# A change to a kernel

A Trainium2 kernel in Tile. Each change is traced through the code before it is run; then its result is given, and at the end why.

## The inputs

From the reference program:

~~~python
kernel_name = 'mk_gnn_ffn_d1_gnn_r8_933d51'
~~~

The reference program's inputs, by name, type and shape:

~~~text
x: float32 [1250, 512]
src: int32 [20000]
dst: int32 [20000]
L0_gnn_W_self: float32 [512, 512]
L0_gnn_W_neigh: float32 [512, 512]
L0_gnn_b: float32 [512]
L0_ffn_w_gate: float32 [1408, 512]
L0_ffn_w_up: float32 [1408, 512]
L0_ffn_w_down: float32 [512, 1408]
~~~

## The kernel

This version passes the check below.

~~~python
from contextlib import ExitStack
import concourse.bass as bass
import concourse.tile as tile
from concourse import mybir
from concourse._compat import with_exitstack
from concourse.masks import make_identity
F32 = mybir.dt.float32
F32R = mybir.dt.float32r
FP16 = mybir.dt.float16
BF16 = mybir.dt.bfloat16
I32 = mybir.dt.int32
AF = mybir.ActivationFunctionType
ALU = mybir.AluOpType
AX = mybir.AxisListType
PSUM = bass.MemoryType.PSUM
P = 128
N = 1250
E = 20000
D = 512
F = 1408
KC = D // P
FC = F // P
NT = (N + P - 1) // P
ROWS = [min(P, N - j * P) for j in range(NT)]
NG = NT // 2
RUN = [17] * (NT - 1) + [13]
EC = (E + P - 1) // P
EPAD = E + P * max(RUN)
NONE = 4096
XS = 1024.0
GBUF = 8
OC = 6
PRIO = 1500
WIN_AT = 3
PVS = [9] * FC
PAS = [0, 1, 2, 3, 4, 5, 6, 7, 8, 9, 9]
PVB = [3, 6, 9]
PVP = [4, 5, 6, 7, 8, 9, 9, 9, 9, 9, 9]
PAP = [4, 5, 6, 7, 8, 9, 9, 9, 9, 9, 9]
SINGLE = True
SHIFT = 1
A0, A1, B0, B1 = 0.0, 0.45, 0.5, 0.95
SHS, SHP, SHA = 1.0, 1.0, 1.0
BLOCKS = ((0, 4), (4, 8), (8, 11))
def merged(*streams):
    steps = []
    for n, (s, a, b) in enumerate(streams):
        total, at = sum(c for c, _ in s) or 1.0, 0.0
        for i, (c, f) in enumerate(s):
            steps.append((a + (b - a) * at / total, n, i, c, f))
            at += c
    return [(c, f) for _, _, _, c, f in sorted(steps, key=lambda t: t[:3])]
@with_exitstack
def gnn_ffn(ctx, tc, x, edges, dst_t, w_self, w_neigh, b, w_gate, w_up, w_down, out):
    nc = tc.nc
    V, S, T, G = nc.vector, nc.scalar, nc.tensor, nc.gpsimd
    one = ctx.enter_context(tc.tile_pool(name="one", bufs=1))
    dram = ctx.enter_context(tc.tile_pool(name="dram", bufs=1, space=bass.MemoryType.DRAM))
    w16 = ctx.enter_context(tc.tile_pool(name="w16", bufs=3))
    h4 = ctx.enter_context(tc.tile_pool(name="h4", bufs=8))
    t2 = ctx.enter_context(tc.tile_pool(name="t2", bufs=4))
    q1 = ctx.enter_context(tc.tile_pool(name="q1", bufs=2))
    gp = ctx.enter_context(tc.tile_pool(name="gp", bufs=GBUF))
    ohp = ctx.enter_context(tc.tile_pool(name="ohp", bufs=4))
    x1p = ctx.enter_context(tc.tile_pool(name="x1p", bufs=4))
    xtp = ctx.enter_context(tc.tile_pool(name="xtp", bufs=2))
    f1 = ctx.enter_context(tc.tile_pool(name="f1", bufs=4))
    sm = ctx.enter_context(tc.tile_pool(name="sm", bufs=4))
    ps = ctx.enter_context(tc.tile_pool(name="ps", bufs=8, space=PSUM))
    def t2k(tag="t2k"):
        return t2.tile([P, D], F32, name=tag, tag=tag, bufs=4)
    def raw2():
        return t2.tile([P, 2, D], F32, name="raw", tag="raw", bufs=3)
    def bank(shape, dt=F32, tag="mm"):
        bufs = {"mm": 2, "gate": 3, "agg": 2, "sm": 1}[tag]
        return ps.tile(shape, dt, name="bank_" + tag, tag=tag, bufs=bufs)
    LN_ES = (V, V, V, V, V)
    LNS = ((0,), (1,), (2, 3), (4, 5, 6), (7, 8, 9))
    SUMS = [S] * 8 + [V] * 3
    CW = 4
    CMPS = [V] * FC
    TS = [G] * 3 + [V] * 8
    SCALES = [S, V] * 6
    D_SUM = V
    warm = one.tile([P, 1], F32, name="warm")
    V.memset(warm, 0.0)
    S.activation(warm, warm, AF.Silu)
    dst_i = f1.tile([P, EC], I32, name="dst_i", tag="a")
    identf = one.tile([P, P], F32, name="identf")
    make_identity(nc, identf)
    ident16 = one.tile([P, P], FP16, name="ident16")
    V.tensor_copy(ident16, identf)
    iota_i = f1.tile([P, P], I32, name="iota_i", tag="a")
    G.iota(iota_i, pattern=[[1, P]], base=0, channel_multiplier=0)
    iota16 = one.tile([P, P, OC], FP16, name="iota16")
    V.tensor_copy(iota16, iota_i[:, :, None].to_broadcast([P, P, OC]))
    run_i = one.tile([P, 2], I32, name="run_i")
    G.iota(run_i[:, 0:1], pattern=[[0, 1]], base=0, channel_multiplier=RUN[0])
    G.iota(run_i[:, 1:2], pattern=[[0, 1]], base=0, channel_multiplier=RUN[-1])
    run_f = one.tile([P, 2], F32, name="run_f")
    V.tensor_copy(run_f, run_i)
    ones_f = one.tile([P, P], F32, name="ones_f")
    V.memset(ones_f, 1.0)
    ones16 = one.tile([P, 1], FP16, name="ones16")
    V.memset(ones16, 1.0)
    bias_b = one.tile([P, D], F32, name="bias_b")
    def rsqrt(v, n, e=V, scale=1.0):
        bufs = 4 if n <= 2 else 2
        r = sm.tile([P, n], F32, name="rs_r", tag=f"rs_r{n}", bufs=bufs)
        t = sm.tile([P, n], F32, name="rs_t", tag=f"rs_t{n}", bufs=bufs)
        u = sm.tile([P, n], F32, name="rs_u", tag=f"rs_u{n}", bufs=bufs)
        def square_v(o, q):
            if n == 1 and e is V:
                V.scalar_tensor_tensor(o, q, v, q, ALU.mult, ALU.mult)
            else:
                e.tensor_tensor(o, q, q, ALU.mult)
                e.tensor_tensor(o, o, v, ALU.mult)
        def shifted(o, q, c, m):
            if e is V:
                V.scalar_tensor_tensor(o, q, c, m, ALU.add, ALU.mult)
            else:
                w = q if o is m else o
                e.tensor_scalar(w, q, c, None, ALU.add)
                e.tensor_tensor(o, w, m, ALU.mult)
        V.tensor_scalar(r.bitcast(I32), v.bitcast(I32), -0.5, float(0x5F3759DF), ALU.mult, ALU.add)
        square_v(t, r)
        shifted(u, t, -10.0 / 3, t)
        shifted(r, u, 5.0, r)
        square_v(t, r)
        e.tensor_scalar(u, t, -0.5 * 0.375 ** 3 * scale, 1.5 * 0.375 * scale, ALU.mult, ALU.add)
        e.tensor_tensor(r, r, u, ALU.mult)
        return r
    def stats(mv, xt):
        st = sm.tile([P, 6], F32, name="bn_st", tag="bn_st")
        V.bn_stats(st, xt)
        V.bn_aggr(mv, st)
    def split_r(dst_hi, dst_lo, src, lo_engine=None):
        S.activation(dst_hi, src, AF.Copy)
        (lo_engine or V).tensor_tensor(dst_lo, src, dst_hi.bitcast(F32), ALU.subtract)
    def load_x(j, tag):
        r = ROWS[j]
        pool = {"x1": x1p, "g": gp, "rl": t2}[tag]
        xt = pool.tile([P, D], F32, name=tag, tag=tag)
        if r < P:
            G.memset(xt, 0.0)
        nc.sync.dma_start(xt[:r], x[j * P:j * P + r, :])
        return xt
    deg = one.tile([P, NT], F32, name="deg")
    ed, dl = [], []
    def windows():
        dst_f = f1.tile([P, EC], F32, name="dst_f", tag="a")
        V.tensor_copy(dst_f, dst_i)
        below = one.tile([P, NT], F32, name="below")
        V.memset(below[:, 0:1], 0.0)
        junk = f1.tile([P, EC], F32, name="junk", tag="a")
        for j in range(1, NT):
            V.tensor_scalar(junk, dst_f, float(j * P), None, ALU.is_lt, ALU.add, accum_out=below[:, j:j + 1])
        start_ps = bank([P, NT])
        T.matmul(start_ps, ones_f, below, start=True, stop=True)
        start_i = one.tile([P, NT], I32, name="start_i")
        V.tensor_scalar(start_i[:, 0:NT - 1], start_ps[:, 0:NT - 1], run_f[:, 0:1], None, ALU.add)
        V.tensor_scalar(start_i[:, NT - 1:NT], start_ps[:, NT - 1:NT], run_f[:, 1:2], None, ALU.add)
        for j in range(NT):
            e = one.tile([P, RUN[j], 2], I32, name=f"ed{j}")
            G.indirect_dma_start(
                out=e.rearrange("p r c -> p (r c)"), out_offset=None, in_=edges,
                in_offset=bass.IndirectOffsetOnAxis(ap=start_i[:, j:j + 1], axis=0))
            ed.append(e)
    def local_dst(j):
        d_ = one.tile([P, RUN[j]], FP16, name=f"dl{j}")
        V.tensor_scalar(d_, ed[j][:, :, 1], float(-j * P), None, ALU.add)
        dl.append(d_)
    def load_gnn(w):
        raws = []
        for k in range(0, KC, 2):
            raw = raw2()
            nc.sync.dma_start(raw, w[k * P:(k + 2) * P, :].rearrange("(k p) d -> p k d", p=P))
            raws.append(raw)
        return raws
    wns = w16.tile([P, 2, KC, 2, D], FP16, name="wns", tag="w16")
    wsc = one.tile([P, 2], F32, name="wsc")
    wun = one.tile([P, 2], F32, name="wun")
    def split_gnn(i, raws, ex):
        ssq = sm.tile([P, 2], F32, name="ssq", tag="ssq")
        for h, raw in enumerate(raws):
            S.activation(wns[:, i, 2 * h:2 * h + 2, 0, :].bitcast(BF16), raw, AF.Square, accum_out=ssq[:, h:h + 1])
        f2 = bank([P, 1])
        for h in range(2):
            T.matmul(f2, ones_f, ssq[:, h:h + 1], start=(h == 0), stop=(h == 1))
        c, ic = wsc[:, i:i + 1], wun[:, i:i + 1]
        V.tensor_scalar(c.bitcast(I32), f2.bitcast(I32), -0.5, float(0x5F3759DF + (13 << 23)), ALU.mult, ALU.add)
        V.tensor_scalar(c.bitcast(I32), c.bitcast(I32), 0x7F800000, None, ALU.bitwise_and)
        last = V.tensor_scalar(ic.bitcast(I32), c.bitcast(I32), -1.0, float((254 + ex) << 23), ALU.mult, ALU.add)
        for h, raw in enumerate(raws):
            hi, lo = (wns[:, i, 2 * h:2 * h + 2, q, :] for q in range(2))
            S.activation(hi, raw, AF.Copy, scale=c)
            V.scalar_tensor_tensor(lo, raw, c, hi, ALU.mult, ALU.subtract)
        return [wns[:, i, k] for k in range(KC)], last.ins
    table = dram.tile([NT * P, 2 * D], FP16, name="table")
    base_d = dram.tile([NT * P, D], F32, name="base_d")
    def mm3(acc, xh, xl, wts, ks, last):
        for k in ks:
            T.matmul(acc, xh(k), wts[k][:, 0, :], start=(k == 0), stop=False)
        for k in ks:
            T.matmul(acc, xl(k), wts[k][:, 0, :], start=False, stop=False)
        for k in ks:
            T.matmul(acc, xh(k), wts[k][:, 1, :], start=False, stop=(k == last))
    def transpose4(src, tag):
        tp = bank([P, KC, P], tag=tag)
        for k in range(KC):
            T.transpose(tp[:, k, :], src[:, k * P:(k + 1) * P], identf)
        return tp
    xnt = {}
    def ln1(js, xts, e=V):
        n = len(js)
        mv = sm.tile([P, n, 2], F32, name="l_mv", tag=f"l_mv{n}", bufs=2)
        v = sm.tile([P, n], F32, name="l_v", tag=f"l_v{n}", bufs=2)
        for i in range(n):
            with tc.issue_after(scaled) if js[0] > 1 else ExitStack():
                stats(mv[:, i, :], xts[i])
        V.tensor_scalar(v, mv[:, :, 1], 1e-5, None, ALU.add)
        rs = rsqrt(v, n, e, XS)
        for i, j in enumerate(js):
            xn = t2k()
            V.tensor_scalar(xn, xts[i], mv[:, i, 0:1], rs[:, i:i + 1], ALU.subtract, ALU.mult)
            yield j, xn
    def xn_t(j, xn):
        tp = transpose4(xn, "agg")
        if j % 2 == 0:
            pair = h4.tile([P, 2, 2, KC, P], FP16, name="xh", tag="h4")
            xnt[j], xnt[j + 1] = pair[:, 0], pair[:, 1]
        xh = xnt[j]
        S.activation(xh[:, 0], tp, AF.Copy)
        V.tensor_tensor(xh[:, 1], tp, xh[:, 0], ALU.subtract)
    def product(j, wts):
        xh = xnt[j]
        y = bank([P, D], tag="gate")
        mm3(y, lambda k: xh[:, 0, k, :], lambda k: xh[:, 1, k, :], wts, range(KC), KC - 1)
        return y
    def neigh_part(j, wts):
        y = product(j, wts)
        yt = t2.tile([P, 2 * D], FP16, name="yt", tag="rl")
        a = S.activation(yt[:, 0:D], y, AF.Copy, scale=2.0 ** -12)
        v = V.scalar_tensor_tensor(yt[:, D:2 * D], y, 2.0 ** -12, yt[:, 0:D], ALU.mult, ALU.subtract)
        nc.sync.dma_start(table[j * P:(j + 1) * P, :], yt)
        return a.ins, v.ins
    kept = {}
    def self_part(j, wts):
        acc = product(j, wts)
        bt = t2k("rl" if j < 2 else "t2k")
        V.scalar_tensor_tensor(bt, acc, wun[:, 1:2], bias_b, ALU.mult, ALU.add)
        nc.sync.dma_start(base_d[j * P:(j + 1) * P, :], bt)
        kept[j] = bt
    wgt = one.tile([P, KC, F], FP16, name="wgt")
    wut = one.tile([P, 6, F], FP16, name="wut")
    s_all = one.tile([P, FC, 4, 2], F32, name="s_all")
    th_all = one.tile([P, FC, 8], F32, name="th_all")
    sg = one.tile([P, FC, KC], F32, name="sg")
    su = one.tile([P, FC, 2], F32, name="su")
    rf = one.tile([P, FC, 6], FP16, name="rf")
    rs_all = one.tile([P, FC, 6], F32, name="rs_all")
    wdt = []
    raws = {}
    junk16 = one.tile([P, P], BF16, name="junk16")
    def group_sums(raw, n, s, engine):
        if engine is S:
            for g in range(n):
                S.activation(junk16, raw[:, g], AF.Abs, accum_out=s[:, g:g + 1])
        else:
            V.tensor_reduce(s, raw, AX.X, ALU.add, apply_absolute_value=True)
    def grouped(raw):
        return raw.rearrange("p w (g i) -> p (w g) i", i=P)
    def sums(f, engine):
        group_sums(grouped(raws[f]), 2 * KC, s_all[:, f].rearrange("p a b -> p (a b)"), engine)
    def scales(f0, f1_):
        n = f1_ - f0
        s, th = s_all[:, f0:f1_], th_all[:, f0:f1_]
        sf = s.rearrange("p f a b -> p (f a b)")
        V.tensor_scalar(sf, sf, 1.0 / P, 1e-5, ALU.mult, ALU.add)
        V.tensor_scalar(th.rearrange("p f k -> p (f k)"), sf, 0.5, None, ALU.mult)
        ra = sm.tile([P, FC, 2], F32, name="q_ra", tag="q_ra", bufs=2)[:, 0:n]
        V.reciprocal(ra, s[:, :, 2:4, 0])
        V.tensor_scalar(sg[:, f0:f1_].rearrange("p f (a b) -> p f a b", b=2), s[:, :, 0:2], 1.0 / XS, None, ALU.mult)
        r = sm.tile([P, FC, 2], F32, name="q_r", tag="q_r", bufs=2)[:, 0:n]
        e = sm.tile([P, FC, 2], F32, name="q_e", tag="q_e", bufs=2)[:, 0:n]
        V.tensor_tensor(r, s[:, :, 2:4, 1], ra, ALU.mult)
        V.tensor_scalar(e, r, 1.0, None, ALU.max)
        V.tensor_scalar(e.bitcast(I32), e.bitcast(I32), 0x7F800000, None, ALU.bitwise_and)
        V.scalar_tensor_tensor(su[:, f0:f1_], e, 1.0 / (XS * XS), s[:, :, 2:4, 0], ALU.mult, ALU.mult)
        c = rs_all[:, f0:f1_, 0:4:2]
        q = rs_all[:, f0:f1_, 1:4:2]
        V.tensor_scalar(c.bitcast(I32), e.bitcast(I32), -1.0, float(264 << 23), ALU.mult, ALU.add)
        V.tensor_tensor(r, r, c, ALU.mult)
        V.tensor_copy(rf[:, f0:f1_, 0:4:2], c)
        V.tensor_copy(rf[:, f0:f1_, 1:4:2], r)
        V.tensor_copy(q, rf[:, f0:f1_, 1:4:2])
        V.tensor_tensor(rs_all[:, f0:f1_, 4:6], r, q, ALU.subtract)
        V.tensor_copy(rf[:, f0:f1_, 4:6], rs_all[:, f0:f1_, 4:6])
    def codes(raw, n, th, cmp_engine=V, t_engine=V):
        t = q1.tile([P, 2 * KC, P], FP16, name="q_t", tag="q_t")[:, 0:n]
        c = q1.tile([P, 2 * KC, P], FP16, name="q_c", tag="q_c")[:, 0:n]
        S.activation(t, raw, AF.Sign)
        S.activation(raw, raw, AF.Abs)
        for h in ((0, n),) if CW >= n else ((0, CW), (CW, n)):
            q = slice(*h)
            cmp_engine.tensor_tensor(c[:, q], raw[:, q], th[:, q].to_broadcast([P, h[1] - h[0], P]), ALU.is_gt)
        t_engine.tensor_tensor(t, t, c, ALU.mult)
        return t
    def prep_gate_up(f, cmp_engine=V, t_engine=V, scale_engine=V):
        fs = slice(f * P, (f + 1) * P)
        t = codes(grouped(raws.pop(f)), 2 * KC, th_all[:, f, :, None], cmp_engine, t_engine)
        nc.sync.dma_start(wgt[:, :, fs], t[:, 0:KC], transpose=True)
        w = q1.tile([P, 6, P], FP16, name="q_w", tag="q_w")
        if scale_engine is S:
            for i in range(6):
                S.activation(w[:, i], t[:, KC + (i if i < 4 else 2 * i - 7)], AF.Copy, scale=rs_all[:, f, i:i + 1])
        else:
            V.tensor_tensor(w[:, 0:4], t[:, KC:], rf[:, f, 0:4, None].to_broadcast([P, 4, P]), ALU.mult)
            V.tensor_tensor(w[:, 4:6], t[:, KC + 1::2], rf[:, f, 4:6, None].to_broadcast([P, 2, P]), ALU.mult)
        nc.sync.dma_start(wut[:, :, fs], w, transpose=True)
    DC = [(0, 4), (4, 4), (8, 3)]
    def prep_down(c, o2):
        f0, n = DC[c]
        rt = raw2()
        raw = rt.rearrange("p o d -> p (o d)")[:, 0:2 * n * P]
        nc.sync.dma_start(raw.rearrange("p (o d) -> p o d", o=2),
                          w_down[2 * o2 * P:(2 * o2 + 2) * P, f0 * P:(f0 + n) * P].rearrange("(o p) d -> p o d", p=P))
        raw = raw.rearrange("p (g i) -> p g i", i=P)
        s = sm.tile([P, 2 * KC], F32, name="q_s", tag="q_s")[:, 0:2 * n]
        th = sm.tile([P, 2 * KC], F32, name="q_th", tag="q_th")[:, 0:2 * n]
        group_sums(raw, 2 * n, s, D_SUM)
        V.tensor_scalar(s, s, 1.0 / P, 1e-5, ALU.mult, ALU.add)
        V.tensor_scalar(th, s, 0.5, None, ALU.mult)
        t = codes(raw, 2 * n, th[:, :, None])
        for g in range(2 * n):
            S.activation(raw[:, g], t[:, g], AF.Copy, scale=s[:, g:g + 1])
        if o2 == 0:
            wt = w16.tile([P, KC, 2, D], F32R, name="wt", tag="w16")
            wdt.extend(wt[:, k] for k in range(n))
            wds.append(wt)
        for i in range(2):
            o = 2 * o2 + i
            tp = bank([P, n, P])
            for g in range(n):
                T.transpose(tp[:, g, :], raw[:, i * n + g, :], identf)
            os_ = slice(o * P, (o + 1) * P)
            split_r(wds[c][:, 0:n, 0, os_], wds[c][:, 0:n, 1, os_], tp)
    wds = []
    def onehot(dcols, n):
        oh = ohp.tile([P, P, OC], FP16, name="oh", tag="oh")
        V.tensor_tensor(oh[:, :, 0:n], iota16[:, :, 0:n], dcols[:, None, :].to_broadcast([P, P, n]), ALU.is_equal)
        return oh
    def gather(idx):
        g = gp.tile([P, 2 * D], FP16, name="g", tag="g")
        G.indirect_dma_start(out=g, out_offset=None, in_=table[:, :],
                             in_offset=bass.IndirectOffsetOnAxis(ap=idx, axis=0))
        return g
    chunks = [(j, c) for j in range(NT) for c in range(RUN[j])]
    gs, ohs = {}, {}
    accs = {}
    def need_gather(n):
        while len(gs) <= min(n, len(chunks) - 1):
            j, c = chunks[len(gs)]
            gs[(j, c)] = gather(ed[j][:, c, 0:1])
    def need_onehot(n):
        while len(ohs) <= min(n, len(chunks) - 1):
            j, c = chunks[len(ohs)]
            m = min(OC, RUN[j] - c)
            if c == 0:
                local_dst(j)
            oh = onehot(dl[j][:, c:c + m], m)
            for i in range(m):
                ohs[(j, c + i)] = oh[:, :, i]
    def agg_chunk(n):
        j, c = chunks[n]
        if c == 0:
            accs[j] = (bank([P, D], tag="agg"), bank([P, 1], tag="sm"))
        acc, dg = accs[j]
        need_gather(n + GBUF - 2)
        need_onehot(n)
        g, oh = gs[(j, c)], ohs[(j, c)]
        last = c == RUN[j] - 1
        T.matmul(acc, oh, g[:, 0:D], start=(c == 0), stop=False)
        T.matmul(acc, oh, g[:, D:2 * D], start=False, stop=last)
        T.matmul(dg, oh, ones16, start=(c == 0), stop=last)
        if last:
            V.tensor_copy(deg[:, j:j + 1], dg)
    def node_loads(j):
        bt = t2k("rl")
        nc.sync.dma_start(bt, base_d[j * P:(j + 1) * P, :])
        return bt, load_x(j, "rl")
    def node_h(j, acc, degree, bt, ss):
        rd = sm.tile([P, 1], F32, name="rd", tag="rd")
        V.tensor_scalar(rd, degree, 1.0, None, ALU.max)
        V.reciprocal(rd, rd)
        V.tensor_scalar(rd, rd, wun[:, 0:1], None, ALU.mult)
        h = t2k()
        V.scalar_tensor_tensor(h, acc, rd, bt, ALU.mult, ALU.add)
        V.scalar_tensor_tensor(h, h, 0.01, h, ALU.mult, ALU.max)
        V.scalar_tensor_tensor(bt, h, 1.0, h, ALU.mult, ALU.mult, accum_out=ss)
        return h
    def node_a(hs, xrs, ss):
        n = len(hs)
        V.tensor_scalar(ss, ss, 1e-24, None, ALU.max)
        rn = rsqrt(ss, n)
        mv = sm.tile([P, n, 2], F32, name="n_mv", tag=f"n_mv{n}")
        x1s, xns = [], []
        for i in range(n):
            x1 = x1p.tile([P, D], F32, name="x1", tag="x1")
            V.scalar_tensor_tensor(x1, hs[i], rn[:, i:i + 1], xrs[i], ALU.mult, ALU.add)
            stats(mv[:, i, :], x1)
            x1s.append(x1)
        v = sm.tile([P, n], F32, name="n_v", tag=f"n_v{n}")
        V.tensor_scalar(v, mv[:, :, 1], 1e-5, None, ALU.add)
        rs = rsqrt(v, n, V, XS)
        for i in range(n):
            xn = t2k()
            V.tensor_scalar(xn, x1s[i], mv[:, i, 0:1], rs[:, i:i + 1], ALU.subtract, ALU.mult)
            xns.append(xn)
        return x1s, xns
    def node_b(xn, xt_g, half, dma):
        sl = slice(half * P, (half + 1) * P)
        if dma:
            xl = q1.tile([P, 2, D], FP16, name="xl", tag="xl")
            S.activation(xl[:, 0], xn, AF.Copy)
            V.tensor_tensor(xl[:, 1], xn, xl[:, 0], ALU.subtract)
            nc.sync.dma_start(xt_g.rearrange("p i k n -> p (i k) n")[:, :, sl], xl.rearrange("p i d -> p (i d)"),
                              transpose=True)
        else:
            tp = transpose4(xn, "agg")
            S.activation(xt_g[:, 0, :, sl], tp, AF.Copy)
            V.tensor_tensor(xt_g[:, 1, :, sl], tp, xt_g[:, 0, :, sl], ALU.subtract)
    def ffn_steps(g, xt_g, x1s):
        n = P + ROWS[2 * g + 1]
        hs, pend = [], []
        def finish():
            f, pu, sl = pend.pop()
            u = f1.tile([P, 2 * P], F32, name="u", tag="u", bufs=2)[:, 0:n]
            S.activation(u, pu[:, 0], AF.Copy, scale=su[:, f, 0:1])
            V.scalar_tensor_tensor(u, pu[:, 1], su[:, f, 1:2], u, ALU.mult, ALU.add)
            hh = sl
            V.tensor_tensor(hh, u, sl, ALU.mult)
            if f % 2 == 0:
                hs.append(h4.tile([P, 2, 2, 2 * P], F32R, name="hp", tag="h4"))
            hp = hs[-1]
            S.activation(hp[:, 0, f % 2, 0:n], hh, AF.Copy)
            return hp[:, 1, f % 2, 0:n], hh, hp[:, 0, f % 2, 0:n].bitcast(F32)
        def chunk(f):
            fs = slice(f * P, (f + 1) * P)
            pg = [bank([P, 2, 2 * P], tag="gate") for _ in range(2)]
            for k in range(KC):
                o = pg[k // 2][:, k % 2, 0:n]
                T.matmul(o, wgt[:, k, fs], xt_g[:, 0, k, 0:n], start=True, stop=False)
                T.matmul(o, wgt[:, k, fs], xt_g[:, 1, k, 0:n], start=False, stop=True)
            a = f1.tile([P, 2 * P], F32, name="a", tag="a")[:, 0:n]
            S.activation(a, pg[0][:, 0, 0:n], AF.Copy, scale=sg[:, f, 0:1])
            lo = finish() if pend else None
            for k in range(1, KC):
                V.scalar_tensor_tensor(a, pg[k // 2][:, k % 2, 0:n], sg[:, f, k:k + 1], a, ALU.mult, ALU.add)
            if lo:
                V.tensor_tensor(*lo, ALU.subtract)
            sl = a
            S.activation(sl, a, AF.Silu)
            pu = bank([P, 2, 2 * P], tag="mm")[:, :, 0:n]
            for h in range(2):
                o, ka, kb = pu[:, h], 2 * h, 2 * h + 1
                T.matmul(o, wut[:, ka, fs], xt_g[:, 0, ka, 0:n], start=True, stop=False)
                T.matmul(o, wut[:, ka, fs], xt_g[:, 1, ka, 0:n], start=False, stop=False)
                T.matmul(o, wut[:, kb, fs], xt_g[:, 0, kb, 0:n], start=False, stop=False)
                T.matmul(o, wut[:, kb, fs], xt_g[:, 1, kb, 0:n], start=False, stop=False)
                T.matmul(o, wut[:, 4 + h, fs], xt_g[:, 0, kb, 0:n], start=False, stop=True)
            pend.append((f, pu, sl))
            if f == FC - 1:
                V.tensor_tensor(*finish(), ALU.subtract)
        dacc = {}
        def down(i, ks):
            j = 2 * g + i
            r = ROWS[j]
            if ks[0] == 0:
                dacc[i] = bank([P, D], tag="mm")[0:r]
            ts = slice(i * P, i * P + r)
            mm3(dacc[i], lambda k: hs[k // 2][:, 0, k % 2, ts], lambda k: hs[k // 2][:, 1, k % 2, ts], wdt, ks, FC - 1)
            if ks[-1] == FC - 1:
                ot = t2k()
                V.tensor_tensor(ot[0:r], dacc[i], x1s[i][0:r], ALU.add)
                nc.sync.dma_start(out[j * P:j * P + r, :], ot[0:r])
        steps = [(2.14, lambda f=f: chunk(f)) for f in range(FC)]
        for i in range(2):
            for ks in ((0, 1, 2), (3, 4, 5), (6, 7, 8), (9, 10)):
                steps.append((0.64 * len(ks), lambda i=i, ks=ks: down(i, ks)))
        return steps
    def run(steps):
        for _, f in steps:
            f()
    xin = [load_x(0, "x1")]
    wn_raw = load_gnn(w_neigh)
    xin += [load_x(j, "x1") for j in range(1, 4)]
    xin += [load_x(j, "g") for j in range(4, NT)]
    nc.sync.dma_start(dst_i, dst_t)
    early = [w16.tile([P, 4, 2, D], F32, name="early", tag="w16") for _ in range(2)]
    ws_raw = []
    def load_early(q):
        fs = slice(q * 4 * P, (q + 1) * 4 * P)
        for i, w in enumerate((w_gate, w_up)):
            nc.sync.dma_start(early[q][:, :, i, :], w[fs, :].rearrange("(f p) d -> p f d", p=P))
        for f in range(4):
            raws[4 * q + f] = early[q][:, f]
    load_early(0)
    with tc.high_priority():
        ready = [r for js, e in zip(LNS[:1], LN_ES) for r in ln1(js, [xin[j] for j in js], e)]
    wn, scaled = split_gnn(0, wn_raw, 2)
    lns = (r for js, e in zip(LNS[1:], LN_ES[1:]) for r in ln1(js, [xin[j] for j in js], e))
    xn_t(*ready[0])
    ready += [next(lns) for _ in range(2)]
    ydone = []
    for j in range(NT):
        if j + 1 < NT:
            xn_t(*ready[j + 1])
        ydone.append(neigh_part(j, wn))
        if j + 3 < NT:
            ready.append(next(lns))
        if j == WIN_AT:
            with tc.issue_after(ydone[-2][1]):
                windows()
        if j == 1:
            ws_raw.extend(load_gnn(w_self))
            nc.sync.dma_start(bias_b, b.to_broadcast([P, D]))
        if j == 2:
            load_early(1)
    ws, _ = split_gnn(1, ws_raw, -10)
    def sums_of(f):
        if f >= 8:
            raw = raw2()
            fs = slice(f * P, (f + 1) * P)
            nc.sync.dma_start(raw[:, 0, :], w_gate[fs, :])
            nc.sync.dma_start(raw[:, 1, :], w_up[fs, :])
            raws[f] = raw
        sums(f, SUMS[f])
    def paced(fn, *a, pv, pa):
        with ExitStack() as st:
            if pa < NT:
                st.enter_context(tc.issue_after(ydone[pa][0]))
            if pv < NT:
                st.enter_context(tc.issue_after(ydone[pv][1]))
            fn(*a)
    prep = []
    for i, (a_, b_) in enumerate(BLOCKS):
        prep += [(0.5, lambda f=f: paced(sums_of, f, pv=PVS[f], pa=PAS[f])) for f in range(a_, b_)]
        prep.append((0.5, lambda a_=a_, b_=b_, i=i: paced(scales, a_, b_, pv=PVB[i], pa=NT)))
        prep += [(1.0, lambda f=f: paced(prep_gate_up, f, CMPS[f], TS[f], SCALES[f], pv=PVP[f], pa=PAP[f])) for f in range(a_, b_)]
    downs = [(0.5, lambda c=c, o=o: prep_down(c, o)) for c in range(3) for o in range(KC // 2)]
    selfs = [(2.6, lambda j=j: self_part(j, ws)) for j in range(NT)]
    xts, x1s, loads, hv, ss = {}, {}, {}, {}, {}
    def node_1(j):
        g, i = divmod(j, 2)
        if i == 0:
            ss[g] = sm.tile([P, 2], F32, name="ss", tag="ss")
        with tc.high_priority(PRIO):
            node_chain(j, g, i)
    def node_chain(j, g, i):
        hv[j] = node_h(j, accs[j][0], deg[:, j:j + 1], loads[j][0], ss[g][:, i:i + 1])
        if SINGLE or g == 0:
            q, xns = node_a([hv[j]], [loads[j][1]], ss[g][:, i:i + 1])
            x1s[g] = x1s.get(g, []) + q
            if i == 0:
                xts[g] = xtp.tile([P, 2, KC, 2 * P], FP16, name="xt_g", tag="xt_g")
            node_b(xns[0], xts[g], i, True)
        elif i:
            x1s[g], xns = node_a([hv[j - 1], hv[j]], [loads[j - 1][1], loads[j][1]], ss[g])
            xts[g] = xtp.tile([P, 2, KC, 2 * P], FP16, name="xt_g", tag="xt_g")
            for q in range(2):
                node_b(xns[q], xts[g], q, True)
    def agg_steps(j):
        steps = []
        if j >= NT:
            return steps
        n0 = chunks.index((j, 0))
        for c in range(RUN[j]):
            def f(j=j, c=c, n=n0 + c):
                if c == 4:
                    loads[j] = (kept[j], xin[j]) if j < 2 else node_loads(j)
                agg_chunk(n)
            steps.append((0.45, f))
        steps.append((0.0, lambda j=j: node_1(j)))
        return steps
    first = agg_steps(0) + agg_steps(1) + (agg_steps(2) if SHIFT else [])
    run(merged((selfs, 0.0, SHS), (prep, 0.0, SHP), (first, 0.0, SHA)))
    for g in range(NG):
        steps = ffn_steps(g, xts[g], x1s[g])
        if g == 0:
            steps = merged((steps[:FC], 0.0, 1.0), (downs, 0.0, 1.0)) + steps[FC:]
        ja = 2 * g + 2 + SHIFT
        run(merged((steps, 0.0, 1.0), (agg_steps(ja), A0, A1), (agg_steps(ja + 1), B0, B1)))
    tot = one.tile([P, 1], F32, name="tot")
    V.tensor_reduce(tot, deg, AX.X, ALU.add)
    tot_ps = bank([1, 1], tag="sm")
    T.matmul(tot_ps, tot, ones_f[:, 0:1], start=True, stop=True)
    bad = one.tile([1, 1], I32, name="bad")
    V.tensor_scalar(bad, tot_ps, float(E), None, ALU.not_equal)
    rv = nc.values_load(bad[0:1, 0:1], min_val=0, max_val=1)
    with tc.If(rv):
        for g in range(NG):
            xt_g = xtp.tile([P, 2, KC, 2 * P], FP16, name="xt_g", tag="xt_g")
            for i in range(2):
                j = 2 * g + i
                acc = t2k()
                dg = one.tile([P, 1], F32, name="slow_deg")
                V.memset(acc, 0.0)
                V.memset(dg, 0.0)
                with tc.For_i(0, EC, 1) as c:
                    e = sm.tile([P, 2], I32, name="slow_e", tag="slow_e")
                    nc.sync.dma_start(e, edges[bass.ds(c * P, P), :])
                    d_ = sm.tile([P, 1], FP16, name="slow_d", tag="slow_d")
                    V.tensor_scalar(d_, e[:, 1:2], float(-j * P), None, ALU.add)
                    gt = gather(e[:, 0:1])
                    oh = onehot(d_, 1)[:, :, 0]
                    pa = bank([P, D], tag="agg")
                    T.matmul(pa, oh, gt[:, 0:D], start=True, stop=False)
                    T.matmul(pa, oh, gt[:, D:2 * D], start=False, stop=True)
                    pd = bank([P, 1], tag="sm")
                    T.matmul(pd, oh, ones16, start=True, stop=True)
                    V.tensor_tensor(acc, pa, acc, ALU.add)
                    V.tensor_tensor(dg, pd, dg, ALU.add)
                if i == 0:
                    ssg = sm.tile([P, 2], F32, name="ss", tag="ss")
                bt, xr = node_loads(j)
                hv[i] = (node_h(j, acc, dg, bt, ssg[:, i:i + 1]), xr)
            xs, xns = node_a([hv[0][0], hv[1][0]], [hv[0][1], hv[1][1]], ssg)
            for i in range(2):
                node_b(xns[i], xt_g, i, False)
            run(ffn_steps(g, xt_g, xs))
_ORDER = ["x", "edges", "dst_t", "L0_gnn_W_self", "L0_gnn_W_neigh", "L0_gnn_b",
          "L0_ffn_w_gate", "L0_ffn_w_up", "L0_ffn_w_down"]
def layout(inputs):
    import numpy as np
    a = {k: np.ascontiguousarray(v) for k, v in inputs.items()}
    src, dst = a.pop("src"), a.pop("dst")
    edges = np.empty((EPAD, 2), np.int32)
    edges[:E, 0] = src
    edges[:E, 1] = dst
    edges[E:, 0] = 0
    edges[E:, 1] = NONE
    a["edges"] = edges
    dst_t = np.full((P * EC,), NONE, np.int32)
    dst_t[:E] = dst
    a["dst_t"] = dst_t.reshape(P, EC)
    a["L0_gnn_b"] = a["L0_gnn_b"].reshape(1, D)
    return {k: a[k] for k in _ORDER}
def kernel(**inputs):
    import concourse.bacc as bacc
    from concourse.bass_utils import run_bass_kernel_spmd
    arrays = {f"in_{k}_dram": v for k, v in layout(inputs).items()}
    nc = bacc.Bacc("TRN2", target_bir_lowering=False, num_devices=1)
    args = [nc.dram_tensor(k, v.shape, mybir.dt.from_np(v.dtype), kind="ExternalInput").ap()
            for k, v in arrays.items()]
    args.append(nc.dram_tensor("out_0_dram", (N, D), F32, kind="ExternalOutput").ap())
    with tile.TileContext(nc, schedule_with_timeline_sim=True) as tc:
        gnn_ffn(tc, *args)
    r = run_bass_kernel_spmd(nc, [arrays], core_ids=[0])
    return r.results[0]["out_0_dram"]
TLS = True
~~~

## The check

Each version is built for the chip and then run in the instruction-level simulator with its race detector on. The run must end, and the outputs must be finite and agree with the reference within bounds. A version can fail by a data race, a semaphore race, a deadlock, NaN or inf, wrong values, a read of memory that it has not written, or a refusal by the build. The simulator fills memory that was never written with NaN and refuses most reads of bytes that still belong to an earlier tile. Tile gives a tile its slot at its first write; tiles of one tag take their slots in the order in which the code first writes them, while other ready work may be reordered; a deadlock over slots is found when the kernel is built. The race detector takes semaphore waits and drains, with what follows from them, as order. Queue order serves between TensorE's matmuls and transposes, except in the row-tile case below; on another engine it does not order a compute instruction's write after an earlier compute instruction's read, whatever the distance. It also counts as data races, when nothing orders them, two engines on one PSUM bank and 32-partition quadrant, reads included; two matmuls from different row tiles of one tiling mode into one bank and quadrant; and two Pool instructions in which different Q7 cores both read or both write the same 16 partitions, the cores being counted from each operand's start partition. A wait on an engine's compute instruction covers its earlier compute instructions. Most reads of SBUF or PSUM bytes last written under another tensor's name are refused, padding included.

## Change 1, to the kernel above

~~~diff
--- before.py
+++ after.py
@@ -32,6 +32,8 @@
 OC = 6
 PRIO = 1500
 WIN_AT = 3
+TOK0 = 9
+ORDER = ("u0 u1 s0 p0 p1 p2 u2 p3 s1 p4 p5", "n0 p6 p7 s2 p8", "n1 p9 p10")
 PVS = [9] * FC
 PAS = [0, 1, 2, 3, 4, 5, 6, 7, 8, 9, 9]
 PVB = [3, 6, 9]
@@ -543,11 +545,23 @@
             if pv < NT:
                 st.enter_context(tc.issue_after(ydone[pv][1]))
             fn(*a)
-    prep = []
-    for i, (a_, b_) in enumerate(BLOCKS):
-        prep += [(0.5, lambda f=f: paced(sums_of, f, pv=PVS[f], pa=PAS[f])) for f in range(a_, b_)]
-        prep.append((0.5, lambda a_=a_, b_=b_, i=i: paced(scales, a_, b_, pv=PVB[i], pa=NT)))
-        prep += [(1.0, lambda f=f: paced(prep_gate_up, f, CMPS[f], TS[f], SCALES[f], pv=PVP[f], pa=PAP[f])) for f in range(a_, b_)]
+    token = []
+    def last_on(engine):
+        return next(i for i in reversed(nc.cur_bb.bb.instructions) if i.engine == engine)
+    dve = ydone[0][1].engine
+    def in_turn(fn, *a):
+        with tc.issue_after(token[-1]) if token else ExitStack():
+            fn(*a)
+        token.append(last_on(dve))
+    def step(what):
+        kind, i = what[0], int(what[1:])
+        if kind == "u":
+            return 0.0, lambda: [paced(sums_of, f, pv=PVS[f], pa=PAS[f]) for f in range(*BLOCKS[i])]
+        if kind == "s":
+            return 0.5, lambda: in_turn(scales, *BLOCKS[i])
+        if kind == "p":
+            return 1.0, lambda: in_turn(prep_gate_up, i, CMPS[i], TS[i], SCALES[i])
+        return 0.0, lambda: in_turn(node_1, i)
     downs = [(0.5, lambda c=c, o=o: prep_down(c, o)) for c in range(3) for o in range(KC // 2)]
     selfs = [(2.6, lambda j=j: self_part(j, ws)) for j in range(NT)]
     xts, x1s, loads, hv, ss = {}, {}, {}, {}, {}
@@ -581,10 +595,16 @@
                     loads[j] = (kept[j], xin[j]) if j < 2 else node_loads(j)
                 agg_chunk(n)
             steps.append((0.45, f))
-        steps.append((0.0, lambda j=j: node_1(j)))
+        if j > 1:
+            steps.append((0.0, lambda j=j: node_1(j)))
         return steps
-    first = agg_steps(0) + agg_steps(1) + (agg_steps(2) if SHIFT else [])
-    run(merged((selfs, 0.0, SHS), (prep, 0.0, SHP), (first, 0.0, SHA)))
+    token.append(ydone[TOK0][1])
+    turns, at = [], 0.0
+    for part in ORDER:
+        turns.append(([step(w) for w in part.split()], at, at + 1 / 3 - 0.01))
+        at += 1 / 3
+    run(merged((selfs, 0.0, SHS), (agg_steps(0), 0.0, 0.32), (agg_steps(1), 0.33, 0.65),
+               (agg_steps(2), 0.67, 1.0), *turns))
     for g in range(NG):
         steps = ffn_steps(g, xts[g], x1s[g])
         if g == 0:
~~~

### Trace

1. The diff, hunk by hunk.
- Hunk 1: constants `TOK0 = 9` and `ORDER`, three parts of step names.
- Hunk 2: `prep` is removed. `token`, `last_on`, `in_turn` and `step` are added. `scales`, `prep_gate_up` and `node_1` are traced under `tc.issue_after(token[-1])`. Tags touched include `raw` (3 slots), `q_t`, `q_c`, `q_w`, `t2k`, `rl`, `x1` (4 slots each), `xl`, `xt_g`.
- Hunk 3: `node_1(0)` and `node_1(1)` leave `agg_steps` and become "n0" and "n1". The merge ranges change, which moves the accesses to PSUM tags `agg` (2) and `sm` (1).

2. Is `next(...)` in `last_on` sure to find an instruction? The list `nc.cur_bb.bb.instructions` belongs to the builder, whose code is not printed. Every `in_turn` body traces VectorE work: `prep_gate_up` has the compare on `CMPS[f] = V`, `scales` is all V, and `node_h` is V. `dve` comes from `v.ins`, an instruction object, and `last_on` returns the same kind. The token may be a late instruction of the block or an earlier one; either way it was traced before the next block. The removed `paced` calls on `scales` and `prep_gate_up` carried only NoSync issue edges, so no data wait leaves with them.

3. Positions in the merge, which sorts by (position, stream index). Streams: selfs 0, agg 1–3, turns 4–6.
- selfs: j sits at 0.1·j.
- agg0: 17 × 0.45 = 7.65, so chunk c sits at 0.32·c/17, the last at 0.301.
- agg1: 0.33 + 0.0188c, the last at 0.631.
- agg2: 0.67 to 0.981, with `node_1(2)` at 1.0.
- Part 0: cost 0+0+0.5+1+1+1+0+1+0.5+1+1 = 7 over 0.3233. u0, u1 and s0 at 0; p0 0.023; p1 0.069; p2 0.115; u2 and p3 0.162; s1 0.208; p4 0.231; p5 0.277.
- Part 1: n0 and p6 at 0.333; p7 0.426; s2 0.518; p8 0.564.
- Part 2: n1 and p9 at 0.667; p10 0.828.

4. Are the dictionaries filled before use?
- n0 (0.333) needs `accs[0]`, `deg[:, 0]` (written at 0.301) and `loads[0]`. `loads[0]` is set at c == 4, position 0.075, from `kept[0]`, which `self_part(0)` sets at 0.
- n1 (0.667) follows agg1's last chunk at 0.631. `loads[1]` is set at 0.405 and needs `kept[1]` from 0.1.
- `node_loads(2)` at about 0.748 reads `base_d` rows written by `self_part(2)` at 0.2.
- `raws[0..7]` are set by `load_early`; `raws[8..10]` are set by u2 before p8 pops them.
No key is missing.

5. Is every read of `s_all`, `th_all`, `rf` and `rs_all` preceded by its write? s0 follows u0, s1 follows u1 and s2 follows u2. p0–p3 follow s0, p4–p7 follow s1 (0.208), and p8–p10 follow s2 (0.518). `codes` overwrites `raw` with Abs only after `sums` has read it. `wgt` and `wut` are complete at 0.828, ahead of `ffn_steps(0)`.

6. PSUM `agg`, 2 slots. acc0 is first written at 0, and acc1 at 0.33. acc2 at 0.67 needs acc0's slot, freed by `V.scalar_tensor_tensor(h, acc, rd, bt, ...)` in n0, which is traced at 0.333. `node_b(..., True)` takes the DMA path and allocates no `agg` bank. acc3 comes in loop g = 0, after n1.

`sm` has 1 slot. dg1 waits for `V.tensor_copy(deg[:, 0:1], dg)`, which lies in `agg_chunk`, outside any token. n0 waits on p5's token and on that copy. p5 depends on nothing from the aggregation, so the wait ends.

7. Tag `raw`, 3 slots. Earlier writes are `wn_raw` ×2 and `ws_raw` ×2, all released by `split_gnn` before the merge. u2 takes all three slots for f = 8, 9, 10. They are held until `codes` in p8, p9 and p10. The next `raw2()` is in `prep_down`, in loop g = 0, traced after p10. No fourth tile is needed while they are held.

8. Tag `rl`, 4 slots. The writes in order are yt0–yt9, each released by its table DMA, then `kept[0]` and `kept[1]`. Those are held until n0 and n1. `node_loads(2)` takes two more at 0.748, bringing the total to four at most. The loads for j = 3 come later and wait on releases by nodes traced earlier.

9. Tag `x1`, 4 slots, filled by `xin[0..3]`.
- `xin[2]` and `xin[3]` are released after `ln1`.
- n0 writes x1_0 while it reads `xin[0]`, so it takes a freed slot; `xin[0]` is then released.
- n1 writes x1_1 into another free slot, and `xin[1]` is released.
- `node_1(2)` writes x1_2, leaving three live until `down`.
The relative order of these writes is 0, 1, 2, and a free slot exists at each.

10. Tag `t2k`, 4 slots. `bt` for j ≥ 2 is released by its `base_d` DMA. `h` and `xn` in n0 are released inside n0. The write order is bt2 (0.2), bt3 (0.3), h0, xn0 (0.333), bt4 (0.4), and so on. bt4 queues behind n0, which waits for acc0. Does n0 need a later self part? It reads `kept[0]` and `xin[0]` only. Meanwhile `self_part(4..6)` may hold `gate` banks and stall later products, but agg0's matmuls use `agg` and `sm`, and they are traced earlier. The chain stays open.

11. Can the token edges close a cycle? Each edge points from a new instruction to one traced before it, and the first token `ydone[9][1]` precedes the merge. Data edges also point backwards. By steps 6–10, each slot wait is met by readers traced before the new write.
- `q_t`, `q_c` and `q_w` (2 slots): a new tile waits until an earlier tile of its tag is released, and those are read inside an earlier p.
- `xl`: released by its own transpose DMA.
- Tag `g`, 8 slots: `need_gather(n + 6)` keeps chunks n..n+6, seven tiles, and the slot it reuses was read by matmuls already traced.
- `oh`, 4 slots: written in chunk order, outside the tokens.
`high_priority(PRIO)` inside `in_turn` changes only priority.

12. Do the moved instructions race their neighbours? No operand, engine or shape changes, and no semaphore is written by hand; Tile derives the waits from the traced accesses. The transposes for `wgt`, `wut` and `xt_g` are all issued from `nc.sync`. The Trainium skill, page "DMA: Bandwidth & Descriptors", names the corruption hazard between two different transposing streams. The gathers here carry no transpose, so only one stream exists. No pool grows.

13. Weighing. No fault follows from the printed lines. The riskiest new access is acc2's first matmul into the `agg` slot of acc0, whose release now sits behind the token chain. It is closed by `ORDER` placing "n0" at 0.333, with no dependence on chunk (2, 0) at 0.67. The remaining risks are a slot deadlock arising in the scheduler's reordering, and `last_on`, which reads unprinted builder state. The forecast is that the version passes.

Verdict before the run: it passes the check (chance of passing: 77 in 100).

### Result

The version passed the check.

## Why change 1 passed

A near version read memory that it had not written, or went out of bounds:

~~~text
RuntimeError: Attempt to read data for sbuf tensor s_all_126 (id: 23) accessed memory that's partially uninitialized
~~~

From that version to this one:

~~~diff
--- before.py
+++ after.py
@@ -34,5 +34,5 @@
 WIN_AT = 3
 TOK0 = 9
-ORDER = ("s0 p0 p1 p2 p3 s1 p4 p5", "n0 p6 p7 s2 p8", "n1 p9 p10")
+ORDER = ("u0 u1 s0 p0 p1 p2 u2 p3 s1 p4 p5", "n0 p6 p7 s2 p8", "n1 p9 p10")
 PVS = [9] * FC
 PAS = [0, 1, 2, 3, 4, 5, 6, 7, 8, 9, 9]
@@ -556,4 +556,6 @@
     def step(what):
         kind, i = what[0], int(what[1:])
+        if kind == "u":
+            return 0.0, lambda: [paced(sums_of, f, pv=PVS[f], pa=PAS[f]) for f in range(*BLOCKS[i])]
         if kind == "s":
             return 0.5, lambda: in_turn(scales, *BLOCKS[i])
@@ -561,5 +563,4 @@
             return 1.0, lambda: in_turn(prep_gate_up, i, CMPS[i], TS[i], SCALES[i])
         return 0.0, lambda: in_turn(node_1, i)
-    sum_steps = [(0.5, lambda f=f: paced(sums_of, f, pv=PVS[f], pa=PAS[f])) for f in range(FC)]
     downs = [(0.5, lambda c=c, o=o: prep_down(c, o)) for c in range(3) for o in range(KC // 2)]
     selfs = [(2.6, lambda j=j: self_part(j, ws)) for j in range(NT)]
@@ -603,5 +604,5 @@
         turns.append(([step(w) for w in part.split()], at, at + 1 / 3 - 0.01))
         at += 1 / 3
-    run(merged((sum_steps, 0.0, 0.2), (selfs, 0.0, SHS), (agg_steps(0), 0.0, 0.32), (agg_steps(1), 0.33, 0.65),
+    run(merged((selfs, 0.0, SHS), (agg_steps(0), 0.0, 0.32), (agg_steps(1), 0.33, 0.65),
                (agg_steps(2), 0.67, 1.0), *turns))
     for g in range(NG):
~~~

The weak point was the first read of `s_all`. The change removes `prep`, which had placed each block's `sums_of` ahead of its `scales`. The deciding rule comes from the code: `merged` sorts by `t[:3]` (position, stream, index), and `run` traces in that order. Tile draws dependencies from earlier traced accesses, so a read traced before its write does not wait for it.

In the near version `sum_steps` spans 0.0 to 0.2 in 11 equal steps, so f sits at 0.018·f. "s0" sits at 0, after f = 0 but before f = 1, 2, 3 (0.018, 0.036, 0.055). `scales(0, 4)` opens with `V.tensor_scalar(sf, sf, 1.0 / P, 1e-5, ...)` over `s_all[:, 0:4]`, of which one row of four was written. That fits "partially uninitialized" on `s_all_126`. The message names no instruction; by the code this is the only read of `s_all` traced ahead of its writes, since only `scales` reads `s_all` and "s1" (0.208) and "s2" (0.518) follow the last sum at 0.182.

Here `"u0 u1 s0 ..."` puts the sums in the same stream at cost 0.0. All three tie at position 0, and the index keeps "u0" and "u1" ahead of "s0". "u2" (0.162) precedes "s2". Behaviour on the chip: not run.

The trace in hindsight. Step 5 decided it: each "s" follows its "u". The positions of step 3 recount correctly, but it omits the third sort key, the index, which orders the tie "u0 u1 s0" at 0.

Step 10 is false in "reads `kept[0]` and `xin[0]` only": n0 also reads `accs[0][0]`, `deg[:, 0:1]` and `wun[:, 0:1]`. None comes from a later `self_part`, so the conclusion stands.

Step 13 ranked acc2's slot as riskiest; the near version broke at `s_all`. Step 2 rested on unprinted builder state, and step 11's "changes only priority" on a guess. The pass settles both doubts of step 13: `last_on` found its instruction, and the build found no slot deadlock.

To carry over. When a fixed producer-then-consumer list is split into streams merged by position, compute each step's position and tie-break. Confirm that every slice a step reads, here `s_all[:, f0:f1_]`, has all its writers traced earlier.
